# A change to a kernel

A Trainium2 kernel in Tile for eight cores. Each change is traced through the code before it is run; then its result is given, and at the end why.

## The inputs

From the reference program:

~~~python
kernel_name = 'mk_flamingo_gated_d1_seqx_r4_38a899'
~~~

The reference program's inputs, by name, type and shape, before any split over the cores:

~~~text
x: bfloat16 [8, 256, 256]
ctx_512: bfloat16 [8, 256, 128]
g_xattn: bfloat16 [1]
g_ffn: bfloat16 [1]
L0_xattn_Wq: bfloat16 [256, 256]
L0_xattn_bq: bfloat16 [256]
L0_xattn_Wk: bfloat16 [128, 256]
L0_xattn_bk: bfloat16 [256]
L0_xattn_Wv: bfloat16 [128, 256]
L0_xattn_bv: bfloat16 [256]
L0_xattn_Wo: bfloat16 [256, 256]
L0_xattn_bo: bfloat16 [256]
L0_ffn_w1: bfloat16 [8, 256, 704]
L0_ffn_w3: bfloat16 [8, 256, 704]
L0_ffn_w2: bfloat16 [8, 704, 256]
~~~

## The kernel

This version passes the check below.

~~~python
from concourse import bass, mybir
from concourse.libnrt import ArmIdentity, get_dma_mask_from_physical
BF = mybir.dt.bfloat16
F32 = mybir.dt.float32
ALU = mybir.AluOpType
ACT = mybir.ActivationFunctionType
AX = mybir.AxisListType
GROUPS = [list(range(8))]
EIGHT = ("core_a", "core_b", "hbm")
PLACE = {a.logical: a.pa for a in (ArmIdentity(k, n=128) for k in range(128))}
LIMIT = 78.0
F0 = (0, 384)
FN = (384, 320)
def split_mask(mask, n):
    engines = [k for k in range(16) if mask >> k & 1]
    return [sum(1 << k for k in engines[i::n]) for i in range(n)]
def input_shard_spec():
    return {
        "x": (EIGHT, None, None),
        "ctx_512": (EIGHT, None, None),
        "L0_ffn_w1": (EIGHT, None, None),
        "L0_ffn_w3": (EIGHT, None, None),
        "L0_ffn_w2": (EIGHT, None, None),
    }
def kernel(tc, ins, outs):
    nc = tc.nc
    with (
        tc.sbuf_pool(name="const", bufs=1) as cp,
        tc.sbuf_pool(name="work", bufs=2) as wp,
        tc.sbuf_pool(name="pt", bufs=8) as ptp,
        tc.psum_pool(name="ps_s", bufs=2) as pss,
        tc.psum_pool(name="ps_m", bufs=4) as psm,
    ):
        with tc.manual_schedule():
            body(tc, nc, ins, outs[0], cp, wp, ptp, pss, psm)
def body(tc, nc, ins, out, cp, wp, ptp, pss, psm):
    xcr = cp.tile([128, 2, 256], BF, name="xcr")
    x2r = cp.tile([128, 2, 256], BF, name="x2r")
    every = cp.tile([128, 2, 8, 256], BF, name="every")
    safe_all = cp.tile([16, 8, 4], BF, name="safe_all")
    xcr_x = cp.tile([128, 2, 256], BF, name="xcr_x")
    x2r_x = cp.tile([128, 2, 256], BF, name="x2r_x")
    every_x = cp.tile([128, 2, 8, 256], BF, name="every_x")
    brow = cp.tile([128, 2, 16, 32], BF, name="brow")
    nc.vector.memset(brow[:], 0.0)
    ones = cp.tile([128, 256], BF, name="ones")
    nc.vector.memset(ones[:], 1.0)
    zeros = cp.tile([128, 272], BF, name="zeros")
    nc.vector.memset(zeros[:], 0.0)
    wk_pad = cp.tile([128, 16, 32], BF, name="wk_pad")
    nc.vector.memset(wk_pad[:, :, 16:32], 0.0)
    wq_pad = cp.tile([128, 2, 16, 32], BF, name="wq_pad")
    nc.vector.memset(wq_pad[:, :, :, 16:32], 0.0)
    member = cp.tile([128, 4], BF, name="member")
    nc.vector.memset(member[:], 0.0)
    for j in range(4):
        nc.vector.memset(member[32 * j:32 * j + 32, j:j + 1], 1.0)
    bv_row = cp.tile([128, 256], BF, name="bv_row")
    nc.vector.memset(bv_row[:], 0.0)
    wo = cp.tile([128, 3, 256], BF, name="wo")
    nc.vector.memset(wo[:, 2, :], 0.0)
    v_aug = cp.tile([128, 2, 16, 17], BF, name="v_aug")
    nc.vector.memset(v_aug[:, :, :, 16:17], 1.0)
    x_sb = cp.tile([128, 2, 256], BF, name="x_sb")
    x_in = ins["x"][0, :, :].rearrange("(p t) d -> t p d", t=2)
    nc.sync.dma_start(out=x_sb[:, 0, :], in_=x_in[0])
    ctx_sb = cp.tile([128, 2, 128], BF, name="ctx_sb")
    nc.scalar.dma_start(out=ctx_sb[:], in_=ins["ctx_512"][0, :, :].rearrange("(p k) c -> p k c", k=2))
    wk_sb = cp.tile([128, 256], BF, name="wk_sb")
    nc.sync.dma_start(out=wk_sb[:], in_=ins["L0_xattn_Wk"][:, :])
    wq_sb = cp.tile([128, 2, 256], BF, name="wq_sb")
    nc.scalar.dma_start(out=wq_sb[:], in_=ins["L0_xattn_Wq"][:, :].rearrange("(k p) c -> p k c", p=128))
    nc.scalar.preload_act_table(ACT.Exp)
    nc.sync.dma_start(out=x_sb[:, 1, :], in_=x_in[1])
    g_sb = cp.tile([128, 2], BF, name="g_sb")
    nc.sync.dma_start(out=g_sb[:, 0:1], in_=ins["g_xattn"][:].unsqueeze(0).partition_broadcast(128))
    nc.sync.dma_start(out=g_sb[:, 1:2], in_=ins["g_ffn"][:].unsqueeze(0).partition_broadcast(128))
    wv_sb = cp.tile([128, 256], BF, name="wv_sb")
    nc.sync.dma_start(out=wv_sb[:], in_=ins["L0_xattn_Wv"][:, :])
    nc.sync.dma_start(out=bv_row[0:1, :], in_=ins["L0_xattn_bv"][:].unsqueeze(0))
    nc.sync.dma_start(out=wo[0:1, 2, :], in_=ins["L0_xattn_bo"][:].unsqueeze(0))
    nc.sync.dma_start(out=wo[:, 0:2, :], in_=ins["L0_xattn_Wo"][:, :].rearrange("(k p) o -> p k o", p=128))
    w1_sb = cp.tile([128, 2, 704], BF, name="w1_sb")
    w3_sb = cp.tile([128, 2, 704], BF, name="w3_sb")
    w2_sb = cp.tile([128, 6, 256], BF, name="w2_sb")
    nc.sync.dma_start(out=w1_sb[:], in_=ins["L0_ffn_w1"][0, :, :].rearrange("(k p) f -> p k f", p=128))
    nc.sync.dma_start(out=w3_sb[:], in_=ins["L0_ffn_w3"][0, :, :].rearrange("(k p) f -> p k f", p=128))
    nc.sync.dma_start(out=w2_sb[:, 0:5, :], in_=ins["L0_ffn_w2"][0, 0:640, :].rearrange("(k p) f -> p k f", p=128))
    nc.sync.dma_start(out=w2_sb[0:64, 5, :], in_=ins["L0_ffn_w2"][0, 640:704, :])
    mhalf = cp.tile([128, 1], F32, name="mhalf")
    nc.gpsimd.memset(mhalf[:], -0.5)
    for i, b in ((1, "L0_xattn_bk"), (0, "L0_xattn_bq")):
        nc.gpsimd.dma_start(out=brow[0:1, i, :, 0:16], in_=ins[b][:].unsqueeze(0).rearrange("o (h i) -> o h i", i=16))
    ident = cp.tile([128, 128], BF, name="ident")
    nc.gpsimd.affine_select(
        out=ident[:], in_=ones[:, 0:128], compare_op=ALU.is_equal, fill=0.0, base=0,
        pattern=[[-1, 128]], channel_multiplier=1,
    )
    tg = cp.tile([128, 2], F32, name="tg")
    warm = psm.tile([128, 256], F32, name="warm", tag="m")
    def warm_up(n):
        for _ in range(n):
            nc.tensor.matmul(warm[:], lhsT=ones[:, 0:128], rhs=ones[:], start=True, stop=True)
    def turn(src, dst, evac, wide=False):
        n = src.shape[1] // 128
        if wide:
            ps = pss.tile([128, 2048], BF, name="ps_t", tag="s")[:, 0:n * 128].rearrange("p (k c) -> p k c", k=n)
        else:
            ps = psm.tile([128, n, 128], BF, name="ps_t", tag="m")
        for k in range(n):
            nc.tensor.transpose(ps[:, k, :], src[:, k * 128:(k + 1) * 128], ident[:])
        evac(out=dst, in_=ps[:, :, :])
    def power(rs):
        nc.gpsimd.tensor_tensor(out=rs[:], in0=rs[:], in1=mhalf[:], op=ALU.pow)
    def rstd(var, name, eps, engine=nc.gpsimd):
        rs = wp.tile([128, 1], F32, name=name)
        engine.tensor_scalar(out=rs[:], in0=var, scalar1=eps, scalar2=None, op0=ALU.add)
        power(rs)
        return rs
    ctxT = cp.tile([128, 2, 128], BF, name="ctxT")
    kT = cp.tile([128, 4, 256], BF, name="kT")
    km = cp.tile([128, 4], F32, name="km")
    km4 = cp.tile([128, 4, 4], BF, name="km4")
    qTs = [cp.tile([128, 4, 128], BF, name=f"qT{t}") for t in range(2)]
    safes = [cp.tile([128, 1], F32, name=f"safe{g}") for g in range(4)]
    mvs = [cp.tile([128, 2], F32, name=f"mv{t}") for t in range(2)]
    xnTs = [cp.tile([128, 2, 128], BF, name=f"xnT{t}") for t in range(2)]
    wk_l = wk_pad[:].rearrange("p h i -> p (h i)")
    wq_l = wq_pad[:].rearrange("p k h i -> p k (h i)")
    b_l = brow[:].rearrange("p b h i -> p b (h i)")
    V, A = nc.vector.tensor_copy, nc.scalar.copy
    def stats(t):
        st = wp.tile([128, 6], F32, name="st")
        nc.vector.bn_stats(out=st[:], in_=x_sb[:, t, :])
        nc.vector.bn_aggr(out=mvs[t][:], in_=st[:])
    def normed(t, rs, engine=nc.vector):
        xn = wp.tile([128, 256], BF, name="xn")
        engine.tensor_scalar(out=xn[:], in0=x_sb[:, t, :], scalar1=mvs[t][:, 0:1], scalar2=rs[:], op0=ALU.subtract, op1=ALU.mult)
        return xn
    def bias(ps, b, c, n):
        nc.tensor.matmul(ps, lhsT=b_l[:, b, c * 128:(c + 1) * 128], rhs=ones[:, 0:n], start=True, stop=False)
    def idle(ps, n):
        for _ in range(n):
            nc.tensor.matmul(ps, lhsT=zeros[:, 0:128], rhs=ones[:, 0:ps.shape[1]], start=False, stop=False)
    def key(ps, c):
        nc.tensor.matmul(ps, lhsT=wk_l[:, c * 128:(c + 1) * 128], rhs=ctxT[:], start=False, stop=True)
    def query(ps, t, c):
        for k in range(2):
            nc.tensor.matmul(ps, lhsT=wq_l[:, k, c * 128:(c + 1) * 128], rhs=xnTs[t][:, k, :], start=False, stop=(k == 1))
    def bound_keys(c, n, src):
        nc.vector.tensor_reduce(out=km[:, c:c + n], in_=src, axis=AX.X, op=ALU.max, apply_absolute_value=True)
        nc.gpsimd.tensor_tensor(
            out=km4[:, c:c + n, :], in0=km[:, c:c + n].unsqueeze(2).to_broadcast([128, n, 4]),
            in1=member[:].unsqueeze(1).to_broadcast([128, n, 4]), op=ALU.mult,
        )
    def largest(qm, src):
        nc.vector.tensor_reduce(out=qm, in_=src, axis=AX.X, op=ALU.max, apply_absolute_value=True)
    def bound(c2, qm, b_ps):
        for cc in range(2):
            nc.tensor.matmul(
                b_ps[:, 4 * cc:4 * cc + 4], lhsT=qm[:, cc:cc + 1].to_broadcast([128, 128]), rhs=km4[:, 2 * c2 + cc, :],
                start=True, stop=True,
            )
    def judge(g, b_ps, limit):
        ok = wp.tile([128, 8], F32, name="ok")
        nc.vector.tensor_scalar(
            out=ok[:], in0=b_ps, scalar1=limit, scalar2=None, op0=ALU.is_le, op1=ALU.min, accum_out=safes[g][:],
        )
    def rest(ps, n):
        for _ in range(n):
            nc.tensor.matmul(ps, lhsT=zeros[:, 0:128], rhs=zeros[:, 0:ps.free_size()], start=True, stop=True)
    def queries(t, c2):
        ps = psm.tile([128, 264], F32, name="q_ps", tag="m")
        for cc in range(2):
            q = ps[:, cc * 128:cc * 128 + 128]
            bias(q, 0, c2 * 2 + cc, 128)
            query(q, t, c2 * 2 + cc)
        return ps
    def largest_queries(ps):
        qm = wp.tile([128, 2], BF, name="qm")
        largest(qm[:], ps[:, 0:256].rearrange("p (c q) -> p c q", c=2))
        return qm
    def judge_queries(t, c2, ps):
        judge(2 * t + c2, ps[:, 256:264], 4.0 * LIMIT)
    def keep_queries(t, c2, ps, scale=1.0, engine=nc.vector):
        engine.tensor_scalar(
            out=qTs[t][:, c2 * 2:c2 * 2 + 2, :], in0=ps[:, 0:256].rearrange("p (c q) -> p c q", c=2),
            scalar1=scale, scalar2=0.25, op0=ALU.mult, op1=ALU.mult,
        )
    def values(extra=0):
        ps = psm.tile([128, 2, 256], F32, name="ps_v", tag="m")
        for k in range(2):
            nc.tensor.matmul(ps[:, k, :], lhsT=ctxT[:, k, :], rhs=wv_sb[:], start=True, stop=False)
            idle(ps[:, k, :], extra)
            nc.tensor.matmul(ps[:, k, :], lhsT=ones[:, 0:128], rhs=bv_row[:], start=False, stop=True)
        return ps
    def keep_values(ps, k):
        nc.vector.tensor_copy(out=v_aug[:, k, :, 0:16], in_=ps[:, k, :].rearrange("p (h i) -> p h i", i=16))
    pts = {}
    o_pss = {}
    ys = {}
    oTs = {}
    rls = {}
    def scores_in(n, shift=None, between=None):
        t, c2, jp = n // 4, n // 2 % 2, n % 2
        s_ps = pss.tile([128, 2, 2, 2, 128], F32, name="s_ps", tag="s")
        if shift is not None:
            for jj in range(2):
                j = jp * 2 + jj
                for cc in range(2):
                    nc.tensor.matmul(
                        s_ps[:, jj, cc, :, :], lhsT=minus[32 * j:32 * j + 16, :],
                        rhs=shift[32 * j:32 * j + 16, c2 * 2 + cc, :].unsqueeze(1).to_broadcast([16, 2, 128]),
                        start=(cc == 0), stop=False,
                    )
        for cc in range(2):
            if between is not None and cc == 1:
                between()
            for kc in range(2):
                for jj in range(2):
                    j, c = jp * 2 + jj, c2 * 2 + cc
                    nc.tensor.matmul(
                        s_ps[:, jj, cc, kc, :],
                        lhsT=kT[32 * j:32 * j + 16, c, kc * 128:(kc + 1) * 128],
                        rhs=qTs[t][32 * j:32 * j + 16, c, :],
                        start=(shift is None), stop=(shift is None or (cc == 1 and kc == 1)),
                    )
        return s_ps
    def scores_out(n, s_ps, shift=None):
        t, c2 = n // 4, n // 2 % 2
        pt = ptp.tile([128, 2, 2, 2, 128], BF, name="pt")
        if n < 4 and shift is None:
            nc.scalar.activation(out=pt[:], in_=s_ps[:], func=ACT.Exp, scale=safes[n // 2][:])
        else:
            nc.scalar.activation(out=pt[:], in_=s_ps[:], func=ACT.Exp)
        pts[n] = pt
    def scores(n, shift=None):
        scores_out(n, scores_in(n, shift), shift)
    def open_sum(t, c2):
        if t == 0:
            o_pss[0, 0] = psm.tile([128, 16, 17], F32, name="o_ps", tag="m")
            o_pss[0, 1] = o_pss[0, 0][:, 8:16, :]
            o_pss[0, 0] = o_pss[0, 0][:, 0:8, :]
        else:
            o_pss[1, c2] = psm.tile([128, 8, 17], F32, name="o_ps", tag="m")[:, :, :]
    def weighted(n, extra=0):
        t, c2, jp = n // 4, n // 2 % 2, n % 2
        if (t, c2) not in o_pss:
            open_sum(t, c2)
        o_ps = o_pss[t, c2]
        if jp == 0:
            nc.tensor.matmul(o_ps, lhsT=zeros[:, 0:128], rhs=zeros[:, 0:136], start=True, stop=False)
        for _ in range(extra):
            nc.tensor.matmul(o_ps, lhsT=zeros[:, 0:128], rhs=zeros[:, 0:136], start=False, stop=False)
        for jj in range(2):
            for cc in range(2):
                h = cc * 4 + jp * 2 + jj
                for kc in range(2):
                    nc.tensor.matmul(
                        o_ps[:, h, :], lhsT=pts[n][:, jj, cc, kc, :], rhs=v_aug[:, kc, c2 * 8 + h, :],
                        start=False, stop=(jp == 1 and jj == 1 and cc == 1 and kc == 1),
                    )
    ons = {}
    def reciprocals(t, c2):
        if c2 == 0:
            oTs[t] = wp.tile([128, 2, 128], BF, name="oT")
            ons[t] = wp.tile([128, 16, 16], BF, name="on")
        rls[t, c2] = wp.tile([128, 8], F32, name="rl")
        nc.vector.reciprocal(out=rls[t, c2][:], in_=o_pss[t, c2][:, :, 16])
    def divide(t, c2):
        nc.vector.tensor_tensor(
            out=ons[t][:, c2 * 8:c2 * 8 + 8, :], in0=o_pss[t, c2][:, :, 0:16],
            in1=rls[t, c2][:].unsqueeze(2).to_broadcast([128, 8, 16]), op=ALU.mult,
        )
    def turn_o(t, c0, n, wide=False):
        turn(ons[t][:].rearrange("p h i -> p (h i)")[:, c0 * 128:(c0 + n) * 128], oTs[t][:, c0:c0 + n, :], V, wide)
    def project_bias(t):
        ys[t] = psm.tile([128, 256], F32, name="y_ps", tag="m")
        nc.tensor.matmul(ys[t][:], lhsT=ones[:, 0:128], rhs=wo[:, 2, :], start=True, stop=False)
    def project(t, c2):
        nc.tensor.matmul(ys[t][:], lhsT=oTs[t][:, c2, :], rhs=wo[:, c2, :], start=False, stop=(c2 == 1))
    def send_x2(t, xc_to, x2_to, sems):
        x2 = wp.tile([128, 256], BF, name="x2")
        total = wp.tile([128, 1], F32, name="total")
        nc.vector.scalar_tensor_tensor(
            out=x2[:], in0=ys[t][:], scalar=tg[:, 0:1], in1=x_sb[:, t, :], op0=ALU.mult, op1=ALU.add, accum_out=total[:],
        )
        xc = wp.tile([128, 256], BF, name="xc")
        nc.vector.tensor_scalar(out=xc[:], in0=x2[:], scalar1=256.0, scalar2=total[:], op0=ALU.mult, op1=ALU.subtract)
        a = cc_.remote_dma_broadcast_einops(xc_to[:, t, :], xc[:], remote_sem=sems[0], rearrange="R (S i) d -> S (R i) d")
        b = cc_.remote_dma_broadcast_einops(x2_to[:, t, :], x2[:], remote_sem=sems[1], rearrange="R (S i) d -> S (R i) d")
        return a, b
    hs_sb = [cp.tile([128, 768], BF, name=f"h{t}") for t in range(2)]
    def ffn_in(xc, evac):
        sq = wp.tile([128, 256], BF, name="sq")
        var = wp.tile([128, 1], F32, name="var")
        nc.scalar.activation(out=sq[:], in_=xc, func=ACT.Square, scale=1.0 / 16.0, accum_out=var[:])
        rs = rstd(var[:], "rsf", 65536e-5)
        xT = wp.tile([128, 2, 128], BF, name="xTf")
        turn(xc, xT[:], evac)
        return rs, xT
    def gate(rs):
        scal = wp.tile([128, 1], F32, name="scal")
        nc.gpsimd.tensor_tensor(out=scal[:], in0=rs[:], in1=tg[:, 1:2], op=ALU.mult)
        return scal
    def ffn_up(w, xT, q):
        f0, n = F0[q], FN[q]
        if q == 0:
            p = pss.tile([128, 1024], F32, name="gu_ps", tag="s")
        else:
            p = psm.tile([128, 512], F32, name="gu_ps", tag="m")
        for k in range(2):
            nc.tensor.matmul(p[:, 0:n], lhsT=xT[:, k, :], rhs=w[:, k, f0:f0 + n], start=(k == 0), stop=(k == 1))
        return p
    def ffn_act(t, q, rs, g_ps, u_ps):
        f0, n = F0[q], FN[q]
        sg = wp.tile([128, 384], BF, name="sg")
        nc.scalar.activation(out=sg[:, 0:n], in_=g_ps[:, 0:n], func=ACT.Silu, scale=rs[:])
        nc.vector.tensor_tensor(out=hs_sb[t][:, f0:f0 + n], in0=sg[:, 0:n], in1=u_ps[:, 0:n], op=ALU.mult)
    def ffn_turn(t, q, hT, evac):
        turn(hs_sb[t][:, q * 384:(q + 1) * 384], hT[:, q * 3:q * 3 + 3, :], evac)
    def ffn_down(f_ps, hT, q):
        for f in range(q * 3, q * 3 + 3):
            nc.tensor.matmul(f_ps[:], lhsT=hT[:, f, :], rhs=w2_sb[:, f, :], start=(f == 0), stop=(f == 5))
    def ffn_out(x2, f_ps, scal):
        res = wp.tile([128, 256], BF, name="res")
        nc.vector.scalar_tensor_tensor(out=res[:], in0=f_ps[:], scalar=scal[:], in1=x2, op0=ALU.mult, op1=ALU.add)
        return res
    out_t = out[:, :, :].rearrange("b (p t) d -> t p b d", t=2)
    def send_home(t, res, sems):
        for arm in tc.SwitchCoreId([mybir.EngineType.Pool, mybir.EngineType.SP], n=128):
            me = arm.logical % 8
            first = arm.logical - me
            home = PLACE[first]
            assert all(PLACE[first + r].die_id == home.die_id for r in range(4))
            sem = sems[0] if me < 4 else sems[-1]
            cc_.remote_dma_fused([
                bass.RemoteDMATransfer(
                    dma_engine_mask=mask,
                    srcs=[res[b * 16:(b + 1) * 16, :]],
                    dsts=[bass.Dst(every[me * 16:(me + 1) * 16, t, b, :], rid=arm.pa.rid, pnc=home.pnc, write_sem=sem.sem)],
                )
                for b, mask in enumerate(split_mask(get_dma_mask_from_physical(arm.pa.phys, home.phys), 8))
            ])
            if me == 0:
                n = len(sems)
                for i in range(n):
                    lo, hi = i * 8 // n, (i + 1) * 8 // n
                    cc_.wait_inc(sems[i], sum(
                        get_dma_mask_from_physical(PLACE[first + r].phys, home.phys).bit_count() for r in range(lo, hi)
                    ), acquire=[every[lo * 16:hi * 16, t, :, :]])
                    nc.sync.dma_start(out=out_t[t][lo * 16:hi * 16], in_=every[lo * 16:hi * 16, t, :, :])
    warm_up(8)
    stats(0)
    rs0 = rstd(mvs[0][:, 1:2], "rs", 1e-5, nc.vector)
    turn(ctx_sb[:].rearrange("p k c -> p (k c)"), ctxT[:], A)
    nc.vector.tensor_copy(out=wk_pad[:, :, 0:16], in_=wk_sb[:].rearrange("p (h i) -> p h i", i=16))
    k0 = [pss.tile([128, 1024], F32, name="k0_ps", tag="s") for c in range(2)]
    for c in range(2):
        bias(k0[c][:, 0:256], 1, c, 256)
    nc.gpsimd.tensor_copy(out=wq_pad[:, :, :, 0:16], in_=wq_sb[:].rearrange("p k (h i) -> p k h i", i=16))
    for c in range(2):
        key(k0[c][:, 0:256], c)
        nc.scalar.copy(out=kT[:, c, :], in_=k0[c][:, 0:256])
    xn0 = normed(0, rs0)
    stats(1)
    rs1 = rstd(mvs[1][:, 1:2], "rs", 1e-5)
    turn(xn0[:], xnTs[0][:], V)
    twin = psm.tile([128, 264], F32, name="twin_ps", tag="m")
    q00 = [psm.tile([128, 128], F32, name="q00_ps", tag="m") for c in range(2)]
    bias(twin[:, 0:128], 0, 0, 128)
    for c in range(2):
        bias(q00[c][:], 0, c, 128)
    query(twin[:, 0:128], 0, 0)
    bias(twin[:, 128:256], 0, 1, 128)
    query(twin[:, 128:256], 0, 1)
    for c in range(2):
        query(q00[c][:], 0, c)
    bound_keys(0, 2, kT[:, 0:2, :])
    qm00 = largest_queries(twin)
    nc.scalar.activation(out=tg[:], in_=g_sb[:], func=ACT.Tanh)
    for c in range(2):
        nc.scalar.mul(out=qTs[0][:, c, :], in_=q00[c][:], mul=0.25)
    with tc.collective(replica_groups=GROUPS, shared_outs=[xcr[:], x2r[:], every[:], safe_all[:], xcr_x[:], x2r_x[:], every_x[:]], sems=15) as cc_:
        k1 = psm.tile([128, 2, 256], F32, name="k1_ps", tag="m")
        for c in range(2):
            bias(k1[:, c, :], 1, c + 2, 256)
            key(k1[:, c, :], c + 2)
        nc.scalar.copy(out=kT[:, 2:4, :], in_=k1[:])
        bound(0, qm00, twin[:, 256:264])
        s0 = scores_in(0)
        xn1 = normed(1, rs1)
        judge(0, twin[:, 256:264], 4.0 * LIMIT)
        scores_out(0, s0)
        turn(xn1[:], xnTs[1][:], V)
        q01 = queries(0, 1)
        scores(1)
        bound_keys(2, 2, kT[:, 2:4, :])
        keep_queries(0, 1, q01)
        qm01 = largest_queries(q01)
        q10 = queries(1, 0)
        qm10 = largest_queries(q10)
        s2 = scores_in(2)
        bound(1, qm01, q01[:, 256:264])
        judge_queries(0, 1, q01)
        scores_out(2, s2)
        v_ps = values()
        bound(0, qm10, q10[:, 256:264])
        judge_queries(1, 0, q10)
        keep_queries(1, 0, q10, safes[2][:])
        for k in range(2):
            keep_values(v_ps, k)
        open_sum(0, 0)
        rest(o_pss[0, 0], 4)
        scores(3)
        q11 = queries(1, 1)
        qm11 = largest_queries(q11)
        rest(o_pss[0, 0], 4)
        scores(4)
        weighted(0, 4)
        bound(1, qm11, q11[:, 256:264])
        judge_queries(1, 1, q11)
        weighted(1, 4)
        scores(5)
        keep_queries(1, 1, q11, safes[3][:])
        nc.gpsimd.memset(w2_sb[64:128, 5, :], 0.0)
        safe4 = cp.tile([128, 4], BF, name="safe4")
        for g in range(4):
            nc.gpsimd.tensor_copy(out=safe4[:, g:g + 1], in_=safes[g][:])
        isafe = cc_.remote_dma_broadcast_einops(safe_all[:], safe4[0:16, :], remote_sem=cc_.sems[7], repeat="R p f -> S p R f")
        for t in range(2):
            nc.gpsimd.memset(hs_sb[t][:, 704:768], 0.0)
        weighted(2, 4)
        weighted(3)
        scores(6)
        reciprocals(0, 0)
        reciprocals(0, 1)
        divide(0, 0)
        divide(0, 1)
        scores(7)
        turn_o(0, 0, 2)
        weighted(4, 4)
        project_bias(0)
        project(0, 0)
        project(0, 1)
        ia, ib = send_x2(0, xcr, x2r, cc_.sems[0:2])
        weighted(5, 4)
        weighted(6)
        weighted(7)
        nc.scalar.preload_act_table(ACT.Silu)
        cc_.wait_inc(cc_.sems[7], isafe, acquire=[safe_all[:]])
        cc_.wait_inc(cc_.sems[0], ia, acquire=[xcr[:, 0, :]])
        reciprocals(1, 0)
        reciprocals(1, 1)
        divide(1, 0)
        divide(1, 1)
        project_bias(1)
        idle(ys[1][:], 4)
        turn_o(1, 0, 2, True)
        rsA, xTA = ffn_in(xcr[:, 0, :], A)
        idle(ys[1][:], 1)
        project(1, 0)
        project(1, 1)
        ja, jb = send_x2(1, xcr, x2r, cc_.sems[2:4])
        gA0 = ffn_up(w1_sb, xTA, 0)
        gA1 = ffn_up(w1_sb, xTA, 1)
        uA0 = ffn_up(w3_sb, xTA, 0)
        uA1 = ffn_up(w3_sb, xTA, 1)
        scalA = gate(rsA)
        ffn_act(0, 0, rsA, gA0, uA0)
        ffn_act(0, 1, rsA, gA1, uA1)
        cc_.wait_inc(cc_.sems[2], ja, acquire=[xcr[:, 1, :]])
        hTA = wp.tile([128, 6, 128], BF, name="hT")
        rsB, xTB = ffn_in(xcr[:, 1, :], V)
        ffn_turn(0, 0, hTA, A)
        ffn_turn(0, 1, hTA, V)
        gB0 = ffn_up(w1_sb, xTB, 0)
        uB0 = ffn_up(w3_sb, xTB, 0)
        gB1 = ffn_up(w1_sb, xTB, 1)
        uB1 = ffn_up(w3_sb, xTB, 1)
        fA = psm.tile([128, 256], F32, name="f_ps", tag="m")
        ffn_down(fA, hTA, 0)
        scalB = gate(rsB)
        ffn_act(1, 0, rsB, gB0, uB0)
        ffn_act(1, 1, rsB, gB1, uB1)
        hTB = wp.tile([128, 6, 128], BF, name="hT")
        ffn_down(fA, hTA, 1)
        ffn_turn(1, 0, hTB, A)
        cc_.wait_inc(cc_.sems[1], ib, acquire=[x2r[:, 0, :]])
        resA = ffn_out(x2r[:, 0, :], fA, scalA)
        send_home(0, resA, [cc_.sems[4], cc_.sems[14]])
        ffn_turn(1, 1, hTB, V)
        fB = psm.tile([128, 256], F32, name="f_ps", tag="m")
        ffn_down(fB, hTB, 0)
        ffn_down(fB, hTB, 1)
        cc_.wait_inc(cc_.sems[3], jb, acquire=[x2r[:, 1, :]])
        resB = ffn_out(x2r[:, 1, :], fB, scalB)
        send_home(1, resB, [cc_.sems[5], cc_.sems[6]])
        unsafe = cp.tile([1, 1], mybir.dt.int32, name="unsafe")
        least = cp.tile([1, 1], F32, name="least")
        nc.vector.tensor_reduce(out=least[:], in_=safe_all[0:1, :, :].rearrange("p r f -> p (r f)"), axis=AX.X, op=ALU.min)
        nc.vector.tensor_scalar(out=unsafe[:], in0=least[:], scalar1=0.5, scalar2=None, op0=ALU.is_lt)
        _, (flag,) = nc.values_load_multi_w_load_instructions(
            unsafe[:],
            engines=[mybir.EngineType.PE, mybir.EngineType.Activation, mybir.EngineType.DVE, mybir.EngineType.Pool, mybir.EngineType.SP],
            min_val=0, max_val=1,
        )
        with tc.If(flag > 0):
            minus = cp.tile([128, 128], BF, name="minus")
            nc.vector.memset(minus[:], -1.0)
            for c2 in range(2):
                keep_queries(1, c2, queries(1, c2))
            incs = []
            for t in range(2):
                mrep = wp.tile([128, 2, 2, 2, 2, 32], BF, name="mrep")
                nc.vector.memset(mrep[:], 0.0)
                for c2 in range(2):
                    for jp in range(2):
                        s_ps = pss.tile([128, 2, 2, 256], F32, name="sq_ps", tag="s")
                        for jj in range(2):
                            j = jp * 2 + jj
                            for cc in range(2):
                                nc.tensor.matmul(
                                    s_ps[:, jj, cc, :], lhsT=qTs[t][32 * j:32 * j + 16, c2 * 2 + cc, :],
                                    rhs=kT[32 * j:32 * j + 16, c2 * 2 + cc, :], start=True, stop=True,
                                )
                        m = wp.tile([128, 2, 2], F32, name="m")
                        nc.vector.tensor_reduce(out=m[:], in_=s_ps[:], axis=AX.X, op=ALU.max)
                        for cc in range(2):
                            nc.vector.tensor_scalar(
                                out=mrep[:, c2, cc, jp, :, 0:16], in0=m[:, :, cc].unsqueeze(2).to_broadcast([128, 2, 16]),
                                scalar1=1.0 / 16.0, scalar2=None, op0=ALU.mult,
                            )
                mT = wp.tile([128, 4, 128], BF, name="mT")
                turn(mrep[:].rearrange("p a b c d i -> p (a b c d i)"), mT[:], V)
                for c2 in range(2):
                    if t == 1 or c2 == 0:
                        open_sum(t, c2)
                for n in range(4 * t, 4 * t + 4):
                    scores(n, mT)
                    weighted(n)
                for c2 in range(2):
                    reciprocals(t, c2)
                    divide(t, c2)
                turn_o(t, 0, 2)
                project_bias(t)
                for c2 in range(2):
                    project(t, c2)
                incs.append(send_x2(t, xcr_x, x2r_x, cc_.sems[8 + 2 * t:10 + 2 * t]))
            for t in range(2):
                for k, r in enumerate((xcr_x, x2r_x)):
                    cc_.wait_inc(cc_.sems[8 + 2 * t + k], incs[t][k], acquire=[r[:, t, :]])
                rs, xT = ffn_in(xcr_x[:, t, :], V)
                scal = gate(rs)
                hT = wp.tile([128, 6, 128], BF, name="hT")
                f_ps = psm.tile([128, 256], F32, name="f_ps", tag="m")
                for q in range(2):
                    g_ps, u_ps = ffn_up(w1_sb, xT, q), ffn_up(w3_sb, xT, q)
                    ffn_act(t, q, rs, g_ps, u_ps)
                    ffn_turn(t, q, hT, V)
                for q in range(2):
                    ffn_down(f_ps, hT, q)
                res = ffn_out(x2r_x[:, t, :], f_ps, scal)
                inc = cc_.remote_dma_broadcast_einops(
                    every_x[:, t, :, :], res[:], remote_sem=cc_.sems[12 + t], repeat="R (b i) d -> S (R i) b d", sizes={"b": 8},
                )
                cc_.wait_inc(cc_.sems[12 + t], inc, acquire=[every_x[:, t, :, :]])
                nc.scalar.dma_start(out=out_t[t], in_=every_x[:, t, :, :])
~~~

## The check

Each version is built for the chip and then run in the instruction-level simulator with its race detector on. The run must end, and the outputs must be finite and agree with the reference within bounds. A version can fail by a data race, a semaphore race, a deadlock, NaN or inf, wrong values, a read of memory that it has not written, or a refusal by the build. The simulator fills memory that was never written with NaN and refuses most reads of bytes that still belong to an earlier tile. Tile gives a tile its slot at its first write; tiles of one tag take their slots in the order in which the code first writes them, while other ready work may be reordered; a deadlock over slots is found when the kernel is built.

## Change 1, to the kernel above

~~~diff
--- before.py
+++ after.py
@@ -187,13 +187,11 @@
             out=qTs[t][:, c2 * 2:c2 * 2 + 2, :], in0=ps[:, 0:256].rearrange("p (c q) -> p c q", c=2),
             scalar1=scale, scalar2=0.25, op0=ALU.mult, op1=ALU.mult,
         )
-    def values(extra=0):
-        ps = psm.tile([128, 2, 256], F32, name="ps_v", tag="m")
-        for k in range(2):
-            nc.tensor.matmul(ps[:, k, :], lhsT=ctxT[:, k, :], rhs=wv_sb[:], start=True, stop=False)
-            idle(ps[:, k, :], extra)
-            nc.tensor.matmul(ps[:, k, :], lhsT=ones[:, 0:128], rhs=bv_row[:], start=False, stop=True)
-        return ps
+    def value_tile():
+        return psm.tile([128, 2, 256], F32, name="ps_v", tag="m")
+    def values(ps, k):
+        nc.tensor.matmul(ps[:, k, :], lhsT=ctxT[:, k, :], rhs=wv_sb[:], start=True, stop=False)
+        nc.tensor.matmul(ps[:, k, :], lhsT=ones[:, 0:128], rhs=bv_row[:], start=False, stop=True)
     def keep_values(ps, k):
         nc.vector.tensor_copy(out=v_aug[:, k, :, 0:16], in_=ps[:, k, :].rearrange("p (h i) -> p h i", i=16))
     pts = {}
@@ -202,33 +200,29 @@
     oTs = {}
     rls = {}
     def scores_in(n, shift=None, between=None):
-        t, c2, jp = n // 4, n // 2 % 2, n % 2
-        s_ps = pss.tile([128, 2, 2, 2, 128], F32, name="s_ps", tag="s")
+        t, c = n // 4, n % 4
+        s_ps = pss.tile([128, 4, 2, 128], F32, name="s_ps", tag="s")
         if shift is not None:
-            for jj in range(2):
-                j = jp * 2 + jj
-                for cc in range(2):
-                    nc.tensor.matmul(
-                        s_ps[:, jj, cc, :, :], lhsT=minus[32 * j:32 * j + 16, :],
-                        rhs=shift[32 * j:32 * j + 16, c2 * 2 + cc, :].unsqueeze(1).to_broadcast([16, 2, 128]),
-                        start=(cc == 0), stop=False,
-                    )
-        for cc in range(2):
-            if between is not None and cc == 1:
+            for j in range(4):
+                nc.tensor.matmul(
+                    s_ps[:, j, :, :], lhsT=minus[32 * j:32 * j + 16, :],
+                    rhs=shift[32 * j:32 * j + 16, c, :].unsqueeze(1).to_broadcast([16, 2, 128]),
+                    start=(j % 2 == 0), stop=False,
+                )
+        for kc in range(2):
+            if between is not None and kc == 1:
                 between()
-            for kc in range(2):
-                for jj in range(2):
-                    j, c = jp * 2 + jj, c2 * 2 + cc
-                    nc.tensor.matmul(
-                        s_ps[:, jj, cc, kc, :],
-                        lhsT=kT[32 * j:32 * j + 16, c, kc * 128:(kc + 1) * 128],
-                        rhs=qTs[t][32 * j:32 * j + 16, c, :],
-                        start=(shift is None), stop=(shift is None or (cc == 1 and kc == 1)),
-                    )
+            for j in (0, 2, 1, 3):
+                nc.tensor.matmul(
+                    s_ps[:, j, kc, :],
+                    lhsT=kT[32 * j:32 * j + 16, c, kc * 128:(kc + 1) * 128],
+                    rhs=qTs[t][32 * j:32 * j + 16, c, :],
+                    start=(shift is None), stop=(shift is None or (j % 2 == 1 and kc == 1)),
+                )
         return s_ps
     def scores_out(n, s_ps, shift=None):
         t, c2 = n // 4, n // 2 % 2
-        pt = ptp.tile([128, 2, 2, 2, 128], BF, name="pt")
+        pt = ptp.tile([128, 4, 2, 128], BF, name="pt")
         if n < 4 and shift is None:
             nc.scalar.activation(out=pt[:], in_=s_ps[:], func=ACT.Exp, scale=safes[n // 2][:])
         else:
@@ -244,22 +238,20 @@
         else:
             o_pss[1, c2] = psm.tile([128, 8, 17], F32, name="o_ps", tag="m")[:, :, :]
     def weighted(n, extra=0):
-        t, c2, jp = n // 4, n // 2 % 2, n % 2
+        t, c2, cc = n // 4, n // 2 % 2, n % 2
         if (t, c2) not in o_pss:
             open_sum(t, c2)
         o_ps = o_pss[t, c2]
-        if jp == 0:
+        if cc == 0:
             nc.tensor.matmul(o_ps, lhsT=zeros[:, 0:128], rhs=zeros[:, 0:136], start=True, stop=False)
         for _ in range(extra):
             nc.tensor.matmul(o_ps, lhsT=zeros[:, 0:128], rhs=zeros[:, 0:136], start=False, stop=False)
-        for jj in range(2):
-            for cc in range(2):
-                h = cc * 4 + jp * 2 + jj
-                for kc in range(2):
-                    nc.tensor.matmul(
-                        o_ps[:, h, :], lhsT=pts[n][:, jj, cc, kc, :], rhs=v_aug[:, kc, c2 * 8 + h, :],
-                        start=False, stop=(jp == 1 and jj == 1 and cc == 1 and kc == 1),
-                    )
+        for j in range(4):
+            for kc in range(2):
+                nc.tensor.matmul(
+                    o_ps[:, cc * 4 + j, :], lhsT=pts[n][:, j, kc, :], rhs=v_aug[:, kc, n % 4 * 4 + j, :],
+                    start=False, stop=(cc == 1 and j == 3 and kc == 1),
+                )
     ons = {}
     def reciprocals(t, c2):
         if c2 == 0:
@@ -366,8 +358,8 @@
     stats(1)
     rs1 = rstd(mvs[1][:, 1:2], "rs", 1e-5)
     turn(xn0[:], xnTs[0][:], V)
+    q00 = [psm.tile([128, 128], F32, name="q00_ps", tag="m") for c in range(2)]
     twin = psm.tile([128, 264], F32, name="twin_ps", tag="m")
-    q00 = [psm.tile([128, 128], F32, name="q00_ps", tag="m") for c in range(2)]
     bias(twin[:, 0:128], 0, 0, 128)
     for c in range(2):
         bias(q00[c][:], 0, c, 128)
@@ -404,25 +396,29 @@
         bound(1, qm01, q01[:, 256:264])
         judge_queries(0, 1, q01)
         scores_out(2, s2)
-        v_ps = values()
+        v_ps = value_tile()
+        values(v_ps, 0)
         bound(0, qm10, q10[:, 256:264])
         judge_queries(1, 0, q10)
         keep_queries(1, 0, q10, safes[2][:])
+        values(v_ps, 1)
         for k in range(2):
             keep_values(v_ps, k)
+        scores(3)
         open_sum(0, 0)
-        rest(o_pss[0, 0], 4)
-        scores(3)
         q11 = queries(1, 1)
         qm11 = largest_queries(q11)
-        rest(o_pss[0, 0], 4)
+        rest(o_pss[0, 0], 3)
         scores(4)
-        weighted(0, 4)
+        weighted(0)
         bound(1, qm11, q11[:, 256:264])
         judge_queries(1, 1, q11)
-        weighted(1, 4)
+        keep_queries(1, 1, q11, safes[3][:])
         scores(5)
-        keep_queries(1, 1, q11, safes[3][:])
+        weighted(1)
+        scores(6)
+        weighted(2)
+        weighted(3)
         nc.gpsimd.memset(w2_sb[64:128, 5, :], 0.0)
         safe4 = cp.tile([128, 4], BF, name="safe4")
         for g in range(4):
@@ -430,12 +426,9 @@
         isafe = cc_.remote_dma_broadcast_einops(safe_all[:], safe4[0:16, :], remote_sem=cc_.sems[7], repeat="R p f -> S p R f")
         for t in range(2):
             nc.gpsimd.memset(hs_sb[t][:, 704:768], 0.0)
-        weighted(2, 4)
-        weighted(3)
-        scores(6)
         reciprocals(0, 0)
+        divide(0, 0)
         reciprocals(0, 1)
-        divide(0, 0)
         divide(0, 1)
         scores(7)
         turn_o(0, 0, 2)
~~~

### Trace

1. The diff, hunk by hunk.
 - `values` splits into `value_tile()` and `values(ps, k)`: tag "m", one bank, `idle` dropped.
 - `scores_in`: `s_ps` goes from `[128, 2, 2, 2, 128]` to `[128, 4, 2, 128]`, tag "s". One call now covers the four heads of one chunk `c`, not two heads `j` of two chunks. The shift branch and flags are rewritten.
 - `scores_out`: `pt` becomes `[128, 4, 2, 128]`.
 - `weighted`: indices and stop condition change.
 - The `q00` and `twin` tile() calls swap.
 - The value matmuls are split around `bound(0, qm10, ...)`; `scores(3)`, `open_sum`, `rest`, `keep_queries(1, 1, ...)`, `scores(6)` and `weighted(1..3)` move; filler matmuls go away.
 - `divide(0, 0)` moves before `reciprocals(0, 1)`.

2. Values. `value_tile()` gives 2 x 256 fp32 = 2048 bytes, one bank. `values(v_ps, 0)` opens with `start=True` on columns 0..255 and closes with the bias row. `values(v_ps, 1)` then opens on 256..511. Its start clears the bits of the whole bank, but group 0 is already closed and its data stays. `bound` and `judge_queries` in between work on `q10`, a different live tile and so a different bank. Both `keep_values` calls come after both groups. Closed.

3. Head indices. Chunk `c = n % 4` holds heads 4c..4c+3 at partitions 32j of `kT` and `qTs`. In `weighted`, n=0 reads `v_aug` heads 0..3 into `o_ps` heads 0..3. n=3 has c2=1, cc=1 and reads heads 12..15 into 4..7 of the second half. n=7 has t=1 and does the same in `o_pss[1, 1]`. Each agrees with `c2 * 8 + cc * 4 + j`. `pts[n][:, j, kc, :]` matches how `s_ps[:, j, kc, :]` was laid out. `safes[n // 2]` covers chunks 0,1 for n=0,1 and 2,3 for n=2,3, which is what the bound measured. Values agree.

4. Accumulation in `o_ps`. For n=0, `cc == 0` issues the zero matmul with start over 136 columns; n=1 adds heads 4..7 and stops at j=3, kc=1. n=2 then starts on the second half of the same bank, which clears the first half's bits. Would that lose a partial sum? The printed order is `weighted(0)`, `weighted(1)`, `weighted(2)`, `weighted(3)`, so the first group has ended. Closed.

5. Slots of tag "m" (4). The `q00`/`twin` swap moves only tile() calls; the first writes still run `bias(twin...)` and then the two `q00`, so slots do not change. Later first writes are: k1, xn1 transpose, q01, q10, v, q11, o_ps(0). Previously o_ps came before q11 because `rest` wrote it. Taken round four slots, q11 follows the xn1 transpose, evacuated long before. o_ps follows q01, whose last reader `judge_queries(0, 1, q01)` is issued earlier. Next, the `turn_o` tile takes q10's slot, o_ps(1,0) takes v's, y_ps takes q11's (its last reader `keep_queries(1, 1, ...)` is now earlier still), and o_ps(1,1) takes o_ps(0)'s, after `divide(0, 1)`. No awaited reader comes after its writer. No deadlock.

6. Tag "s" and `pt`. `s_ps` is 1024 fp32 = 4 KiB, two banks, as before. `scores(6)` needs the slot of n=4, whose exp is issued earlier. `scores(6)` reads `qTs[1]` chunk 2, written by `keep_queries(1, 1, ...)` before it. `scores(4)` and `scores(5)` need chunks 0 and 1, from `keep_queries(1, 0, ...)`. `weighted(2)` reads pt 2, made earlier; eight `pt` buffers hold all eight. Closed.

7. Vector order. `divide(0, 0)` reads `rls[0, 0]` and writes `ons[0]`, which `reciprocals(0, 0)` created. Both come before it. All of n=0..3 has been accumulated by then. Closed.

8. Row tiles and banks in `scores_in`. Before, `s_ps[:, jj, cc, kc, :]` put 512 fp32 per `jj` in one bank, and each bank took a single `j` per call. Now `s_ps[:, j, kc, :]` occupies 256 fp32 per `j`: j=0 and j=1 share the first bank, j=2 and j=3 the second.
 The operands `kT[32 * j:32 * j + 16, ...]` and `qTs[t][32 * j:...]` start at partition 32j, so each `j` is a different row tile.
 First trip, kc=0: j=0 writes bank 0, columns 0..127, from row tile 0; j=2 writes bank 1 from row tile 2; j=1 writes bank 0, columns 256..383, from row tile 1; j=3 writes bank 1. At kc=1, j=0 writes bank 0 again, with row tile 1 two issues back.

9. Does anything keep j=0 and j=1 apart? The Trainium skill's TensorE page says matmuls on different row groups run concurrently with starts about 4 ns apart, and end in order. With 128 columns, each streams for over 50 ns even when warm, so j=1, two issues after j=0, overlaps it. Interleaving a matmul of the other bank delays it by only a few ns.
 Columns differ, but all outputs span 128 partitions, so every quadrant is shared. The Trainium skill's PSUM page says that different row tiles cannot access one bank at the same time, that software must order them, and that two such writes into one bank and quadrant raise a collision at four or more columns. In-order completion does not separate the accesses.

10. Could Tile insert a wait? Both writers are on TensorE, where same-bank pairs get queue order only. That is not enough across row tiles, unless each row tile has its own PSUM tile. The new `s_ps` is one tile for four row tiles, with two per bank. No semaphore or full-array matmul stands between j=0 and j=1. Is it met on every run? `scores_in(0)` lies on the main path, outside `tc.If`, so yes.

11. The shift branch. `start=(j % 2 == 0)` clears a bank once; j=1 finds clear bits and overwrites, and the scores then add. The stop at j odd, kc=1 is the last write of each bank. Arithmetic is sound, but j=0 and j=1 run back to back into one bank from two row tiles. Same fault, reached only when the flag is set.

12. Weighing. Indices, accumulation flags, slots and buffer lifetimes all hold, so neither wrong indexing nor deadlock is expected. What remains is the bank sharing, first met in `scores_in(0)`: unordered TensorE writes from row tiles 0 and 1 into one bank, then 2 and 3 into the other. The forecast is a PSUM bank conflict reported as a race. The doubt is whether the simulator tracks conflicts between two writes of the same engine; if it does not, the values come out right and the version passes.

Verdict before the run: it fails with a data race (chance of passing: 34 in 100).

### Result

The version failed with a data race.

~~~text
concourse.bass_interp.WorkerRaceCondition: Worker process crashed during simulation: 1 (exit code 1), 2 (exit code 1), 3 (exit code 1), 4 (exit code 1), 5 (exit code 1), 6 (exit code 1), 7 (exit code 1), 8 (exit code 1)
Worker 1 raised bass_rust.PsumBankConflict: PSUM bank conflict (core 0): PE WRITE(s_ps_262) and the earlier PE WRITE(s_ps_262) both use PSUM bank 0, partitions 0-31, and nothing orders them: the earlier instruction is PE instruction #70 and engine PE is only synchronized with PE instructions through #52. PSUM collision: two Tensor Engine matmuls from different row tiles (stationary operands at SBUF partitions 0 and 32, tiling mode 32x128) write the same PSUM bank quadrant (partitions 0-127 and 0-127) without ordering. The PE array runs different row tiles of one tiling mode concurrently; on tr [cut]
Prior Instruction I-263 :  PE Matmult wait:S[Activation_88]>=5 out=[dt.float32@s_ps_262_set:[[1024, 128], [1, 128]]] in=[dt.bfloat16@qT0_177_set:[[512, 16], [1, 128]], dt.bfloat16@kT_174_set:[[1024, 16], [1, 128]]] start_tensor_calc=True stop_tensor_calc=True tile_size=(32, 128) tile_position=(0, 0) ldweights=False  layer=timed_kernel
Current Instruction I-265 :  PE Matmult out=[dt.float32@s_ps_262_set+256:[[1024, 128], [1, 128]]] in=[dt.bfloat16@qT0_177_set+16384:[[512, 16], [1, 128]], dt.bfloat16@kT_174_set+32768:[[1024, 16], [1, 128]]] start_tensor_calc=True stop_tensor_calc=True tile_size=(32, 128) tile_position=(32, 0) ldweights=False  layer=timed_kernel
Prior Instruction Traceback:
File "kernel.py", line 35, in kernel
body(tc, nc, ins, outs[0], cp, wp, ptp, pss, psm)
File "kernel.py", line 383, in body
s0 = scores_in(0)
File "kernel.py", line 216, in scores_in
nc.tensor.matmul(
~~~

## Trying a fix

Steps 8 and 9 found this. I-263 is `j` = 0 (tile_position (0, 0)); I-265 is `j` = 1 (row 32), at s_ps_262+256 in bank 0, unordered. The message is cut after "on tr". Each bank needs one `j`; two banks cannot give four, so tiles pair heads across chunks, in step 11's branch too.

~~~diff
--- before.py
+++ after.py
@@ -201,22 +201,24 @@
     rls = {}
     def scores_in(n, shift=None, between=None):
-        t, c = n // 4, n % 4
+        t, c2, jp = n // 4, n // 2 % 2, n % 2
         s_ps = pss.tile([128, 4, 2, 128], F32, name="s_ps", tag="s")
         if shift is not None:
-            for j in range(4):
+            for i in range(4):
+                j, c = jp * 2 + i // 2, c2 * 2 + i % 2
                 nc.tensor.matmul(
-                    s_ps[:, j, :, :], lhsT=minus[32 * j:32 * j + 16, :],
+                    s_ps[:, i, :, :], lhsT=minus[32 * j:32 * j + 16, :],
                     rhs=shift[32 * j:32 * j + 16, c, :].unsqueeze(1).to_broadcast([16, 2, 128]),
-                    start=(j % 2 == 0), stop=False,
+                    start=(i % 2 == 0), stop=False,
                 )
         for kc in range(2):
             if between is not None and kc == 1:
                 between()
-            for j in (0, 2, 1, 3):
+            for i in (0, 2, 1, 3):
+                j, c = jp * 2 + i // 2, c2 * 2 + i % 2
                 nc.tensor.matmul(
-                    s_ps[:, j, kc, :],
+                    s_ps[:, i, kc, :],
                     lhsT=kT[32 * j:32 * j + 16, c, kc * 128:(kc + 1) * 128],
                     rhs=qTs[t][32 * j:32 * j + 16, c, :],
-                    start=(shift is None), stop=(shift is None or (j % 2 == 1 and kc == 1)),
+                    start=(shift is None), stop=(shift is None or (i % 2 == 1 and kc == 1)),
                 )
         return s_ps
@@ -239,17 +241,18 @@
             o_pss[1, c2] = psm.tile([128, 8, 17], F32, name="o_ps", tag="m")[:, :, :]
     def weighted(n, extra=0):
-        t, c2, cc = n // 4, n // 2 % 2, n % 2
+        t, c2, jp = n // 4, n // 2 % 2, n % 2
         if (t, c2) not in o_pss:
             open_sum(t, c2)
         o_ps = o_pss[t, c2]
-        if cc == 0:
+        if jp == 0:
             nc.tensor.matmul(o_ps, lhsT=zeros[:, 0:128], rhs=zeros[:, 0:136], start=True, stop=False)
         for _ in range(extra):
             nc.tensor.matmul(o_ps, lhsT=zeros[:, 0:128], rhs=zeros[:, 0:136], start=False, stop=False)
-        for j in range(4):
+        for i in range(4):
+            h = i % 2 * 4 + jp * 2 + i // 2
             for kc in range(2):
                 nc.tensor.matmul(
-                    o_ps[:, cc * 4 + j, :], lhsT=pts[n][:, j, kc, :], rhs=v_aug[:, kc, n % 4 * 4 + j, :],
-                    start=False, stop=(cc == 1 and j == 3 and kc == 1),
+                    o_ps[:, h, :], lhsT=pts[n][:, i, kc, :], rhs=v_aug[:, kc, c2 * 8 + h, :],
+                    start=False, stop=(jp == 1 and i == 3 and kc == 1),
                 )
     ons = {}
~~~

Entries 0 and 1 of `s_ps` now share one `j` and one bank, entries 2 and 3 the other `j` and bank, so no bank takes two row tiles within a call; a reused slot waits for its exp. `weighted` inverts the map and visits all sixteen heads. Tile sizes are unchanged. `scores(6)` now needs chunks 2 and 3, both written before it. The remaining risk is a fault in the moved calls, where the slot order of tag "m" traces clean. Chance of passing: 88 in 100.

The patched version passed the check.

The run confirms that one row tile per bank in each call passes. The patch cures the fault without added waits. It gives up the change's four heads of one chunk per call, so each tile again holds two heads `j` of two chunks. The moved calls stay and passed only together. The shift branch of step 11 is mended too, but no printed result shows that it ran. The patched version was not run on a chip.

## Why change 1 failed

The rule that decides the case is the one on the Trainium skill's PSUM page: different row tiles may not access one PSUM bank at the same time, and software has to order them. Issue order on TensorE does not do that.

Before the change, `s_ps[:, jj, cc, kc, :]` gave each `jj` 512 fp32, a whole 2 KiB bank, so each bank took one row tile per call. A slot was written again only after its exp had read it.

On a chip, where that page reports error 1004 at four or more columns and these matmuls write 128, harm is expected; not run.

The trace in hindsight. Steps 8 to 10 decided it. Step 10's rule fits this tile, though a separate PSUM tile for each row tile is more than is needed: the patched version keeps one `s_ps` tile and gives each row tile its own bank.

Step 12 left open whether the simulator reports two writes of one engine; the first result settles that it does. Step 11's shift branch had the same layout fault, named by no message.

The moved calls of steps 2, 5 and 7 stand in the patched version, which passed. The head indices of step 3 are replaced there, so its pass does not test that step.

To carry over. When a change regroups matmuls whose stationary operands start at different 32-partition rows, work out which 2 KiB bank and quadrant each one writes: two row tiles of one tiling mode in one bank and quadrant need ordering, since issue order on TensorE does not separate them.
